# A change to a kernel

A Trainium2 kernel in raw Bass. Each change is traced through the code before it is run; then its result is given, and at the end why.

## The inputs

The reference program's inputs, by name, type and shape:

~~~text
L0_attn_u: float32 [8, 512, 256]
L0_attn_in_proj_w: float32 [1552, 256]
L0_attn_conv_w: float32 [1024, 1, 4]
L0_attn_conv_b: float32 [1024]
L0_attn_dt_bias: float32 [8]
L0_attn_A_log: float32 [8]
L0_attn_D: float32 [8]
L0_attn_fc_D_w: float32 [8, 512]
L0_attn_norm_w: float32 [512]
L0_attn_out_proj_w: float32 [256, 512]
L0_ffn_Wr: float32 [256, 8]
L0_ffn_br: float32 [8]
L0_ffn_W1: float32 [8, 256, 1024]
L0_ffn_b1: float32 [8, 1024]
L0_ffn_W2: float32 [8, 1024, 256]
L0_ffn_b2: float32 [8, 256]
L1_attn_Wq: float32 [256, 256]
L1_attn_Wk: float32 [256, 256]
L1_attn_Wv: float32 [256, 256]
L1_attn_Wo: float32 [256, 256]
L1_attn_W_down_kv: float32 [256, 64]
L1_attn_W_up_k: float32 [64, 256]
L1_attn_W_up_v: float32 [64, 256]
L1_ffn_router_w: float32 [8, 256]
L1_ffn_router_b: float32 [8]
L1_ffn_experts_inter: float32 [7, 256, 1024]
L1_ffn_experts_out: float32 [7, 1024, 256]
~~~

## The kernel

This version passes the check below. Parts that the changes do not touch are left out, as marked.

~~~python
from contextlib import ExitStack
import concourse.bass as bass
from concourse import mybir
F32 = mybir.dt.float32
I32 = mybir.dt.int32
BF16 = mybir.dt.bfloat16
ALU = mybir.AluOpType
ACT = mybir.ActivationFunctionType
AX_X = mybir.AxisListType.X
P = 128
D = 256
KD = D // P
BATCH, SEQ = 8, 512
TOK = BATCH * SEQ
NT = TOK // P
CPB = SEQ // P
# ... lines 17 to 21 left out
DI = 512
# ... lines 23 to 25 left out
CONV = DI + 4 * DS
# ... lines 27 to 31 left out
CAP = TOK // NE
# ... lines 33 to 35 left out
LAT = 64
CLAMP = 10000.0
DECAY = 0.01 * 0.01
class Space:
# ... lines 40 to 51 left out
    def sb(self, name, shape, dt=F32):
        return self.mem.enter_context(self.nc.sbuf_tensor(f"{self.name}_{name}", shape, dt))
    def psum(self, name, shape, dt=F32):
        return self.mem.enter_context(self.nc.psum_tensor(f"{self.name}_{name}", shape, dt))
    def sem(self, name):
        self.sems.append(self.nc.alloc_semaphore(name=f"{self.name}_{name}"))
        return self.sems[-1]
class Chain:
    def __init__(self, eng, sem, turn=0, per_turn=0, start=0):
        self.eng, self.sem, self.base, self.n, self.per_turn = eng, sem, turn * per_turn + start, 0, per_turn
    def link(self, ins):
        self.n += 1
        ins.then_inc(self.sem, 1)
    def wait(self):
        self.eng.wait_ge(self.sem, self.base + self.n)
    def step(self, ins):
        self.link(ins)
        self.wait()
# ... lines 70 to 77 left out
    C.before = kept.enter_context(nc.sbuf_tensor("before", [P, P], F32))
    C.after = kept.enter_context(nc.sbuf_tensor("after", [P, P], F32))
# ... lines 80 to 97 left out
def normalise(nc, C, name, x_d, w_d, width, logits, xn_all, xT_d, merge=None):
    G = 2
    TURNS = BATCH // G
    KEEPS = 2 if merge else 1
    with Space(nc, name) as s:
        x = s.sb("x", [P, G, CPB, D])
        xn = s.sb("xn", [P, G, CPB, D])
        xT = s.sb("xT", [P, G, KD, SEQ])
# ... lines 106 to 113 left out
        psL = [s.psum(f"psL{g}", [P, CPB, width]) for g in range(G)]
        w_in = s.sem("w_in")
# ... lines 116 to 132 left out
        with nc.Block() as block:
            @block.sync
            def _(sp):
                sp.dma_start(w[:], w_d.rearrange("(k p) n -> p k n", p=P)).then_inc(w_in, 16)
                for i in range(TURNS):
# ... lines 138 to 143 left out
                    for g in range(G):
# ... lines 145 to 148 left out
                        sp.dma_start(xn_all[:, bass.ds((i * G + g) * CPB, CPB), :], xn[:, g]).then_inc(xn_kept[g], 16)
# ... lines 150 to 152 left out
                        sp.dma_start(xT_d[:, bass.ds((i * G + g) * SEQ, SEQ)].rearrange("(k p) t -> p k t", p=P),
                                     xT[:, g]).then_inc(xT_kept[g], 16)
# ... lines 155 to 160 left out
            def _(dve):
                n_links = CPB + 5
                with dve.Fori(0, TURNS) as i:
                    c = Chain(dve, chain, i, G * n_links)
                    for g in range(G):
                        dve.wait_ge(x_in[g], (i + 1) * 16)
                        if merge:
                            dve.wait_ge(gathered[g], (i + 1) * CPB * 16)
                            for t in range(CPB):
                                at = (i * G + g) * CPB + t
                                nc.vector.scalar_tensor_tensor(
                                    out=x[:, g, t], in0=got[:, g, t],
                                    scalar=merge[3][:, bass.ds(at, 1)], in1=x[:, g, t],
                                    op0=ALU.mult, op1=ALU.add).then_inc(merged, 1)
# ... lines 175 to 189 left out
                        nc.vector.scalar_tensor_tensor(
                            out=var[:, g], in0=spread[:, g], scalar=1.0 / D, in1=diff[:, g],
                            op0=ALU.mult, op1=ALU.add).then_inc(var_ready, 1)
# ... lines 193 to 195 left out
                        for t in range(CPB):
                            nc.vector.tensor_scalar(xn[:, g, t], x[:, g, t], mean[:, g, t:t + 1], rstd[:, g, t:t + 1],
                                                    ALU.subtract, ALU.mult).then_inc(xn_ready, 1)
                    for g in range(G):
                        dve.wait_ge(logits_ready, i * G + g + 1)
                        nc.vector.tensor_copy(logits[:, bass.ds((i * G + g) * CPB, CPB), :], psL[g][:]).then_inc(logits_kept, 1)
                    c.end()
                dve.wait_ge(logits_kept, BATCH)
# ... lines 204 to 232 left out
            def _(pe):
                pe.wait_ge(w_in, 16)
# ... lines 235 to 252 left out
            def _(act):
                with act.Fori(0, TURNS) as i:
                    for g in range(G):
                        act.wait_ge(xT_kept[g], i * 16)
                        act.wait_ge(logits_ready, i * G)
                        for k in range(KD):
                            act.wait_ge(turned, (i * G + g) * KD + k + 1)
                            nc.scalar.copy(xT[:, g, k], psT[g * KD + k][:]).then_inc(xT_ready, 1)
# ... lines 261 to 272 left out
def route(nc, C, name, logits, bias_bc, xn_all, xs_d, first_layer, out):
# ... lines 274 to 277 left out
    with Space(nc, name) as s:
# ... lines 279 to 304 left out
        slot = s.sb("slot", [P, NT])
# ... lines 306 to 319 left out
        with nc.Block() as block:
# ... lines 321 to 344 left out
            def _(dve):
# ... lines 346 to 358 left out
                v.tensor_tensor(lb[:], lb[:], wide(red[:]), ALU.subtract).then_inc(shifted, 1)
# ... lines 360 to 375 left out
                else:
# ... lines 377 to 379 left out
                    v.tensor_tensor(mask[:], hot[0][:], hot[1][:], ALU.add).then_inc(chosen, 1)
# ... lines 381 to 421 left out
def time_steps(nc, C, logits, dt_bias_bc, a_log_bc, dt, a):
    N2 = 2 * NH
    with Space(nc, "steps") as s:
# ... lines 425 to 439 left out
        with nc.Block() as block:
# ... lines 441 to 453 left out
            def _(dve):
# ... lines 455 to 462 left out
                v.tensor_scalar(w[:], u[:], 1.0, None, ALU.add).then_inc(w_ready, 1)
# ... lines 464 to 477 left out
def mamba(nc, C, xT_d, x_d, w, dt, a, out_d, scatter):
# ... lines 479 to 487 left out
    with Space(nc, "mamba") as s:
        w_in = s.sb("w_in", [P, KD, DI + CONV])
# ... lines 490 to 497 left out
        xT = s.sb("xT", [P, KD, SEQ])
# ... lines 499 to 527 left out
        psS = [s.psum(f"psS{j}", [P, 4, P]) for j in range(2)]
        psG = s.psum("psG", [P, 512])
        psY = s.psum("psY", [P, DI])
        psO = [s.psum(f"psO{d}", [P, DI]) for d in range(2)]
# ... lines 532 to 537 left out
        xT_in = s.sem("xT_in")
# ... lines 539 to 581 left out
        def drained(eng, i, use):
            last = use - 2
            if last < BT_AT:
                eng.wait_ge(conv_done, (i + 1) * CT)
            elif last < TAIL_AT:
                eng.wait_ge(tok_ready, i * (2 + CPB) + last - BT_AT + 1)
            elif (last - TAIL_AT) % 2 == 0:
                eng.wait_ge(yT_ready, i * CPB + (last - TAIL_AT) // 2 + 1)
            else:
                eng.wait_ge(o_ready, i * CPB + (last - TAIL_AT) // 2 + 1)
# ... lines 592 to 595 left out
        with nc.Block() as block:
            @block.sync
            def _(sp):
                sp.dma_start(w_in[:], w["in_T"].rearrange("(k p) n -> p k n", p=P)[:, :, 0:DI + CONV]).then_inc(weights_in, 16)
# ... lines 600 to 606 left out
                for i in range(BATCH):
                    if i:
                        sp.wait_ge(bank_ready, (i - 1) * USES + BT_AT)
                    sp.dma_start(xT[:], xT_d[:, i * SEQ:(i + 1) * SEQ].rearrange("(k p) t -> p k t", p=P)).then_inc(xT_in, 16)
# ... lines 611 to 614 left out
                sp.wait_ge(o_ready, BATCH * CPB)
                sp.dma_start(out_d[(BATCH - 1) * SEQ:BATCH * SEQ, :].rearrange("(c p) d -> p c d", p=P), o[:]).then_inc(out_stored, 16)
                sp.wait_ge(out_stored, BATCH * 16)
            @block.tensor
            def _(pe):
# ... lines 620 to 623 left out
                def conv(i, n):
                    m = ORDER[n]
                    if n == 0:
                        pe.wait_ge(xT_in, (i + 1) * 16)
# ... lines 628 to 634 left out
                    for k in range(KD):
                        mm = nc.tensor.matmul(psC[n % 4], w_in[:, k, DI + m * P:DI + (m + 1) * P], xT[:, k],
                                              start=(k == 0), stop=(k == KD - 1))
                    mm.then_inc(conv_made, 1)
                def turn(i, ahead):
                    for n in range(2, CT):
                        conv(i, n)
                    for t in range(CPB):
# ... lines 643 to 646 left out
                        for k in range(KD):
                            mm = nc.tensor.matmul(psO[t % 2][:], xT[:, k, t * P:(t + 1) * P], w_in[:, k, 0:DI],
# ... lines 649 to 757 left out
                with pe.Fori(0, BATCH - 1) as b:
                    turn(b, True)
                turn(BATCH - 1, False)
            @block.scalar
            def _(act):
                act.wait_ge(weights_in, 8 * 16)
                with act.Fori(0, BATCH) as i:
# ... lines 765 to 794 left out
                    for d in range(2):
                        act.wait_ge(bank_ready, i * USES + BT_AT + d + 1)
                        act.wait_ge(grown, i * 6)
                        nc.scalar.copy(Bl[:, d], psA[(BT_AT + d) % 2][:].rearrange("p (t n) -> p t n", t=CPB)).then_inc(tok_ready, 1)
                    for t in range(CPB):
# ... lines 800 to 802 left out
                        nc.scalar.copy(xl[:, t], psA[(XT_AT + t) % 2][:]).then_inc(tok_ready, 1)
                    def tail(t):
# ... lines 805 to 816 left out
                        nc.scalar.copy(yT[:, t % 2], psA[(TAIL_AT + 2 * t) % 2][:].rearrange("p (m t) -> p m t", m=DI // P)).then_inc(yT_ready, 1)
# ... lines 818 to 830 left out
            def _(pool):
# ... lines 832 to 834 left out
                with pool.Fori(0, BATCH) as i:
# ... lines 836 to 881 left out
            def _(dve):
# ... lines 883 to 888 left out
                with dve.Fori(0, BATCH) as i:
# ... lines 890 to 892 left out
                    for d in range(2):
                        v.tensor_copy(dtb[:, d], dt[:, bass.ds(i * CPB, CPB), d * NH:(d + 1) * NH])
                        cp = v.tensor_copy(ab[:, d], a[:, bass.ds(i * CPB, CPB), d * NH:(d + 1) * NH])
                    cp.then_inc(ab_ready, 1)
                    for n in range(0, CT, 2):
                        dve.wait_ge(tap0, i * CT + n + 2)
                        for j in range(1, TAPS):
                            for q in (n, n + 1):
                                ins = v.scalar_tensor_tensor(
                                    out=acc[:, q % 4, j:SEQ], in0=psC[q % 4][:, 0:SEQ - j],
                                    scalar=taps[:, ORDER[q], TAPS - 1 - j:TAPS - j], in1=acc[:, q % 4, j:SEQ],
                                    op0=ALU.mult, op1=ALU.add)
                                if j < TAPS - 1:
                                    c.link(ins)
                                else:
                                    ins.then_inc(conv_done, 1)
# ... lines 909 to 916 left out
                    v.tensor_tensor(near[:], xc[:, 0:DI // P, 0:SEQ], xc[:, 0:DI // P, 2:2 + SEQ], ALU.add).then_inc(near_ready, 1)
                    dve.wait_ge(fd_done, i + 1)
                    dve.wait_ge(xfd_ready, i * CPB)
                    v.tensor_tensor(fd[:], fd_ps, d_bc[:].unsqueeze(1).to_broadcast([P, CPB, NH]), ALU.add).then_inc(fd_ready, 1)
                    def grow(k):
                        for d in range(2):
# ... lines 923 to 931 left out
                            if k:
                                v.tensor_tensor(state[:, d, to], scaled[:, d], psO[d][:], ALU.add).then_inc(state_ready, 1)
                            else:
                                v.tensor_copy(state[:, d, to], psO[d][:]).then_inc(state_ready, 1)
                    def decays(u):
                        t, d = u // 2, u % 2
                        if d == 0:
                            dve.wait_ge(g_ready, i * CPB + t + 1)
                            dve.wait_ge(L_ready, i * U + u)
                            for e in range(2):
                                ins = v.tensor_tensor(Gm[:, e], gT[:, e], tri[e][:], ALU.mult)
                            ins.then_inc(gm_ready, 1)
# ... lines 944 to 954 left out
                    def finish(t):
# ... lines 956 to 964 left out
                        v.tensor_tensor(y[:, b], psY[:], xfd[:, b], ALU.add).then_inc(y_read, 1)
                        dve.wait_ge(y_read, i * CPB + t + 1)
                        dve.wait_ge(off_scaled, i * 6 + [1, 3, 5, 6][t])
                        if 0 < t < CPB - 1:
                            c.step(v.tensor_tensor(yo[:, 0], yo[:, 0], yo[:, 1], ALU.add))
                        v.tensor_tensor(y[:, b], y[:, b], yo[:, 1 if t == 0 else 0], ALU.add).then_inc(summed, 1)
                        dve.wait_ge(summed, i * CPB + t + 1)
                        v.tensor_tensor(y[:, b], y[:, b], zs[:, t], ALU.mult).then_inc(gated, 1)
                    def outputs(t):
# ... lines 974 to 978 left out
                        v.scalar_tensor_tensor(out=o[:, t], in0=psA[(TAIL_AT + 1) % 2][:, 0:D], scalar=rstd[:, t:t + 1],
                                               in1=x[:, t], op0=ALU.mult, op1=ALU.add).then_inc(o_ready, 1)
# ... lines 981 to 998 left out
def one_expert_each(nc, C, w1_d, b1_bc, w2_d, b2_bc, tile_expert, xs_d, ys_d):
# ... lines 1000 to 1003 left out
    with Space(nc, "ffn0") as s:
# ... lines 1005 to 1009 left out
        xT = s.sb("xT", [P, 2, KD, P])
# ... lines 1011 to 1013 left out
        psX = s.psum("psX", [P, KD, P])
        psH = [s.psum(f"psH{j}", [P, HALF]) for j in range(4)]
        psT = [s.psum(f"psT{j}", [P, 4, P]) for j in range(2)]
        psY = s.psum("psY", [P, D])
# ... lines 1018 to 1030 left out
        def pairs(eng, first, last, step):
            n = (last - first) // 2
            with eng.Fori(0, n) as i:
# ... lines 1034 to 1037 left out
        with nc.Block() as block:
# ... lines 1039 to 1052 left out
            def _(pool):
                def load(e):
                    pool.dma_start(w1[:, e * W1N:(e + 1) * W1N].rearrange("p (k n) -> p k n", k=KD),
                                   w1_d[e].rearrange("(k p) n -> p k n", p=P)).then_inc(loaded[e], 16)
                    pool.dma_start(b1[:, e * DFF:(e + 1) * DFF], b1_bc[:, e * DFF:(e + 1) * DFF]).then_inc(loaded[e], 16)
                    pool.dma_start(w2[:, e * W2N:(e + 1) * W2N].rearrange("p (k n) -> p k n", k=FT),
                                   w2_d[e].rearrange("(k p) n -> p k n", p=P)).then_inc(loaded[e], 16)
                    pool.dma_start(b2[:, e * D:(e + 1) * D], b2_bc[:, e * D:(e + 1) * D]).then_inc(loaded[e], 16)
                load(0)
                for e in range(NE):
                    pool.wait_ge(loaded[e], 4 * 16)
                    if e + 1 < NE:
                        load(e + 1)
                    nc.gpsimd.memset(marked[:, e:e + 1], 0.0).then_inc(experts_in, 1)
            @block.tensor
            def _(pe):
                def turn_x(j, b):
                    pe.wait_ge(xs_in[b], ((j - b) // 2 + 1) * 16 if isinstance(j, int) else (j - b) * 8 + 16)
# ... lines 1071 to 1074 left out
                def up(j, b):
                    at = nc.tensor.value_load(tile_expert[0:1, bass.ds(j, 1)], min_val=0, max_val=NE - 1)
                    pe.wait_ge(experts_in, at + 1)
                    pe.wait_ge(xT_ready, j + 1)
                    if not isinstance(j, int) or j >= 2:
                        pe.wait_ge(h_ready, (j - 1) * 2)
                    for hf in range(2):
                        for k in range(KD):
                            mm = nc.tensor.matmul(psH[2 * b + hf][:], xT[:, b, k],
                                                  w1[:, bass.ds(at * W1N + (k * DFF + hf * HALF), HALF)],
# ... lines 1085 to 1093 left out
                def down(j, b):
                    at = nc.tensor.value_load(tile_expert[0:1, bass.ds(j, 1)], min_val=0, max_val=NE - 1)
                    pe.wait_ge(hT_ready, j * 2 + 2)
                    pe.wait_ge(y_ready, j)
                    for f in range(FT):
                        mm = nc.tensor.matmul(psY[:], hT[:, b, f], w2[:, bass.ds(at * W2N + f * D, D)],
# ... lines 1100 to 1106 left out
                def step(j, b):
                    turn_x(j + 1, 1 - b)
                    up(j + 1, 1 - b)
                    turn_h(j, b)
                    down(j - 1, 1 - b)
# ... lines 1112 to 1116 left out
            def _(act):
                def x_out(j, b):
                    act.wait_ge(x_turned, j + 1)
                    if not isinstance(j, int) or j >= 2:
                        act.wait_ge(up_done, (j - 1) * 2)
                    nc.scalar.copy(xT[:, b], psX[:]).then_inc(xT_ready, 1)
                def relu(j, b):
                    if not isinstance(j, int) or j >= 2:
# ... lines 1125 to 1131 left out
                def step(j, b):
                    x_out(j + 1, 1 - b)
                    relu(j, b)
# ... lines 1135 to 1137 left out
            def _(dve):
                v = nc.vector
                def hidden(j, b):
                    at = v.value_load(tile_expert[0:1, bass.ds(j, 1)], min_val=0, max_val=NE - 1)
                    if not isinstance(j, int) or j >= 2:
                        dve.wait_ge(h_turned, (j - 1) * 2)
                    for hf in range(2):
                        dve.wait_ge(up_done, j * 2 + hf + 1)
                        v.tensor_tensor(h[:, b, hf * HALF:(hf + 1) * HALF], psH[2 * b + hf][:],
                                        b1[:, bass.ds(at * DFF + hf * HALF, HALF)], ALU.add).then_inc(h_ready, 1)
                def result(j, b):
                    at = v.value_load(tile_expert[0:1, bass.ds(j, 1)], min_val=0, max_val=NE - 1)
                    dve.wait_ge(down_done, j + 1)
                    if not isinstance(j, int) or j >= 2:
                        dve.wait_ge(y_stored[b], (j - b) * 8)
                    v.tensor_tensor(y[:, b], psY[:], b2[:, bass.ds(at * D, D)], ALU.add).then_inc(y_ready, 1)
                hidden(0, 0)
                hidden(1, 1)
                def step(j, b):
                    hidden(j + 1, 1 - b)
                    result(j - 1, 1 - b)
# ... lines 1159 to 1161 left out
def full_experts(nc, C, w1_d, w2_d, xs_d, ys_d):
    RT = CAP // P
    with Space(nc, "ffn1") as s:
# ... lines 1165 to 1167 left out
        xT = s.sb("xT", [P, 2, KD, CAP])
        hT = s.sb("hT", [P, FT, CAP])
        y = s.sb("y", [P, RT, D])
        psX = [s.psum(f"psX{k}", [P, CAP]) for k in range(KD)]
        psH = [s.psum(f"psH{j}", [P, CAP]) for j in range(4)]
        psY = [s.psum(f"psY{j}", [P, D]) for j in range(2)]
        w_in = [s.sem(f"w_in{b}") for b in range(2)]
# ... lines 1175 to 1183 left out
        def all_experts(eng, step):
            with eng.Fori(0, N // 2) as i:
# ... lines 1186 to 1188 left out
        with nc.Block() as block:
            @block.sync
            def _(sp):
                for e in range(N):
# ... lines 1193 to 1196 left out
                    sp.dma_start(w1[:, b], w1_d[e].rearrange("(k p) n -> p k n", p=P)).then_inc(w_in[b], 16)
                    sp.dma_start(w2[:, b], w2_d[e].rearrange("(k p) n -> p k n", p=P)).then_inc(w_in[b], 16)
            @block.tensor
            def _(pe):
                def step(e, b):
                    turn = (e - b) * 8 + 16
                    pe.wait_ge(xs_in[b], turn)
                    for k in range(KD):
                        pe.wait_ge(xT_ready, e * KD)
                        for t in range(RT):
                            mm = nc.tensor.transpose(psX[k][:, t * P:(t + 1) * P], xs[:, b, t, k * P:(k + 1) * P], C.ident[:])
                        mm.then_inc(x_turned, 1)
                    pe.wait_ge(w_in[b], turn * 2)
                    pe.wait_ge(xT_ready, (e + 1) * KD)
                    for f in range(FT):
                        pe.wait_ge(hT_ready, e * FT + max(f - 3, 0))
                        for k in range(KD):
                            mm = nc.tensor.matmul(psH[f % 4][:], w1[:, b, k, f * P:(f + 1) * P], xT[:, b, k],
                                                  start=(k == 0), stop=(k == KD - 1))
                        mm.then_inc(up_done, 1)
                    for t in range(RT):
                        pe.wait_ge(hT_ready, (e + 1) * FT)
                        pe.wait_ge(y_ready, e * RT + max(t - 1, 0))
                        for f in range(FT):
                            mm = nc.tensor.matmul(psY[t % 2][:], hT[:, f, t * P:(t + 1) * P], w2[:, b, f],
                                                  start=(f == 0), stop=(f == FT - 1))
                        mm.then_inc(down_done, 1)
                all_experts(pe, step)
            @block.scalar
            def _(act):
                def step(e, b):
                    for k in range(KD):
                        act.wait_ge(x_turned, e * KD + k + 1)
                        act.wait_ge(up_done, e * FT)
                        nc.scalar.copy(xT[:, b, k], psX[k][:]).then_inc(xT_ready, 1)
                    for f in range(FT):
                        act.wait_ge(up_done, e * FT + f + 1)
                        act.wait_ge(down_done, e * RT)
                        nc.scalar.activation(hT[:, f], psH[f % 4][:], ACT.Relu).then_inc(hT_ready, 1)
                all_experts(act, step)
            @block.vector
            def _(dve):
                def step(e, b):
                    for t in range(RT):
                        dve.wait_ge(down_done, e * RT + t + 1)
                        if t == 0:
                            dve.wait_ge(y_stored, e * 16)
                        nc.vector.tensor_copy(y[:, t], psY[t % 2][:]).then_inc(y_ready, 1)
                all_experts(dve, step)
            @block.gpsimd
            def _(pool):
                for e in range(N):
                    pool.wait_ge(y_ready, (e + 1) * RT)
                    pool.dma_start(ys_d[e * CAP:(e + 1) * CAP, :].rearrange("(t p) d -> p t d", p=P), y[:]).then_inc(y_stored, 16)
                pool.wait_ge(y_stored, N * 16)
PAIRS = [(0, 0), (0, 1), (1, 0), (1, 1), (0, 2), (2, 0), (1, 2), (2, 1)]
# ... lines 1253 to 1277 stand in the diff
        v_ready = s.sem("v_ready")
        made = [s.sem(f"made{j}") for j in range(2)]
        taken = [s.sem(f"taken{j}") for j in range(2)]
        high = [s.sem(f"high{j}") for j in range(2)]
        rest_ready = [s.sem(f"rest_ready{j}") for j in range(2)]
        mid = [s.sem(f"mid{j}") for j in range(2)]
# ... lines 1284 to 1422 stand in the diff
                scatter.finish(pool, scattered)
def attend(nc, C, qp_d, kp_d, v_flat, wo_d, x_d, xn_d, ys_d, choice, out_d):
    QUAD = 4
    GROUPS = AH // QUAD
    STRIP = P // QUAD
    PER_G = QUAD * CPB
    PER_B = AH * CPB
    N = BATCH * PER_B
    NG = BATCH * GROUPS
    SCORE, CLIP, FADE, EXP, MIX = 12, 10, 8, 3, 4
    NCL, NP, NPT = 12, 6, 8
    TERMS = 3
    def place(n):
        b, r = divmod(n, PER_B)
        g, r = divmod(r, PER_G)
        t, j = divmod(r, QUAD)
        return b, g, t, j
    def shared_uses():
        uses = {}
        for n in range(-SCORE, N + PER_G + 24):
            if 0 <= n < N:
                uses["turn", n] = len(uses)
# ... lines 1445 to 1447 left out
            if 0 <= b < BATCH and r in (0, 2, 4, 6):
                uses["out", b * CPB + r // 2] = len(uses)
        return uses
    with Space(nc, "att") as s:
        wo = s.sb("wo", [P, GROUPS, D])
# ... lines 1453 to 1470 left out
        psS = [s.psum(f"psS{j}", [P, 2, SEQ]) for j in range(2)]
        psT = [s.psum(f"psT{j}", [P, SEQ]) for j in range(2)]
        psO = [s.psum(f"psO{j}", [P, SEQ]) for j in range(2)]
# ... lines 1474 to 1507 left out
        def drained(eng, kind, i):
            u = use_of[kind, i] - 2
            if u >= 0:
                was, k = use_at[u]
                eng.wait_ge(ends[was], k + 1)
        with nc.Block() as block:
            @block.sync
            def _(sp):
                sp.wait_ge(cleared_wo, 2)
                for j in range(QUAD):
                    sp.dma_start(wo[STRIP * j:STRIP * j + HW, :, :],
                                 wo_d.rearrange("(g j e) n -> j e g n", j=QUAD, e=HW)[j]).then_inc(wo_in, 16)
                for b in range(BATCH + 1):
                    if b < BATCH:
                        if b >= 2:
                            sp.wait_ge(scored, (b - 1) * PER_B // 2)
                        for j, (qa, kb) in enumerate(PAIRS):
                            for dst, src, part in ((qs, qp_d, qa), (ks, kp_d, kb)):
                                sp.dma_start(dst[HW * j:HW * (j + 1), b % 2],
                                             src[b, part].rearrange("(h e) t -> e h t", e=HW)).then_inc(stacked[b % 2], 16)
# ... lines 1528 to 1530 left out
                    if b < BATCH:
# ... lines 1532 to 1535 left out
                sp.wait_ge(out_stored, BATCH * 16)
            @block.gpsimd
            def _(pool):
                nc.gpsimd.memset(wo[:], 0.0).then_inc(cleared_wo, 1)
# ... lines 1540 to 1542 left out
                for b in range(BATCH):
# ... lines 1544 to 1547 left out
                    for k in range(2):
                        for t in range(CPB):
                            at = b * CPB + t
                            nc.gpsimd.indirect_dma_start(
                                out=got[:, k, t, :], out_offset=None, in_=ys_d,
                                in_offset=bass.IndirectOffsetOnAxis(ap=choice.slot[k][:, at:at + 1], axis=0),
# ... lines 1554 to 1563 left out
                    for n, (rows_of, factor) in enumerate(terms):
# ... lines 1565 to 1567 left out
                        nc.gpsimd.tensor_tensor(res[:], res[:], rows_of, ALU.add).then_inc(added, 1)
            @block.tensor
            def _(pe):
# ... lines 1571 to 1590 left out
                def mix(q, k):
                    b, g, t, _ = place(q * QUAD)
                    of = b * GROUPS + g
                    if k == 0:
                        pe.wait_ge(pT_ready, (q + 1) * QUAD)
                        if t == 0 and of >= 2:
                            pe.wait_ge(oT_ready, of - 1)
                        if q == 0:
                            pe.wait_ge(cleared_wo, 2)
                    for j in range(QUAD):
                        at = (b * CPB + k) * D + (g * QUAD + j) * HW
                        mm = nc.tensor.matmul(psO[of % 2][STRIP * j:STRIP * (j + 1), t * P:(t + 1) * P],
# ... lines 1603 to 1614 left out
                def project_out(b, t):
                    pe.wait_ge(oT_ready, (b + 1) * GROUPS)
                    drained(pe, "out", b * CPB + t)
                    for g in range(GROUPS):
                        mm = nc.tensor.matmul(bank_of("out", b * CPB + t)[:, 0:D], oT[:, g, t * P:(t + 1) * P], wo[:, g],
# ... lines 1620 to 1622 left out
                for n in range(-SCORE, N + PER_G + 24):
# ... lines 1624 to 1633 left out
                    if 0 <= b < BATCH and r in (0, 2, 4, 6):
                        project_out(b, r // 2)
            @block.scalar
            def _(act):
# ... lines 1638 to 1647 left out
                def copy(n):
                    act.wait_ge(turned, n + 1)
                    if n >= NPT:
                        act.wait_ge(mixed, (n - NPT) // QUAD + 1)
                    nc.scalar.copy(pT[:, n % NPT], bank_of("turn", n)[:].rearrange("p (k q) -> p k q", k=CPB)).then_inc(pT_ready, 1)
                def copy_spread(g):
# ... lines 1654 to 1656 left out
                    nc.scalar.copy(spread[:, g % 2], bank_of("spread", g)[:]).then_inc(spread_ready, 1)
                act.wait_ge(dist_ready, 1)
                nc.scalar.activation(decay[:], prob[:, 0:CPB], ACT.Exp, scale=-DECAY).then_inc(decay_ready, 1)
                for n in range(-SCORE, N + PER_G + 24):
                    if 0 <= n + EXP < N:
                        exp(n + EXP)
                    if 0 <= n < N:
                        copy(n)
# ... lines 1665 to 1667 left out
            def _(dve):
# ... lines 1669 to 1705 left out
                def result(b, t):
# ... lines 1707 to 1711 left out
                    v.tensor_tensor(out[:, t], bank_of("out", b * CPB + t)[:, 0:D], res[:, t], ALU.add).then_inc(out_ready, 1)
# ... lines 1713 to 1719 left out
                for n in range(-SCORE, N + PER_G + 24):
# ... lines 1721 to 1733 left out
                    if 0 <= b < BATCH and r in (0, 2, 4, 6):
                        result(b, r // 2)
def build(nc, a, out_d):
# ... lines 1737 to 1742 left out
    qp_d, kp_d = (dram(n, (BATCH, 3, D, SEQ), BF16) for n in ("q_parts", "k_parts"))
    N2 = 2 * NH
    with ExitStack() as kept:
# ... lines 1746 to 1750 left out
        choice0.slot = [keep(kept, "slot0", [P, NT], I32)]
# ... lines 1752 to 1764 left out
        choice1.slot = [keep(kept, f"slot1{k}", [P, NT], I32) for k in range(2)]
        choice1.weight = [keep(kept, f"weight1{k}", [P, NT]) for k in range(2)]
        choice1.passed = keep(kept, "passed", [P, NT])
        v_flat = keep(kept, "v_all", [P, NT * D + HW])
        v_all = v_flat[:, 0:NT * D].rearrange("p (t d) -> p t d", t=NT)
        with ExitStack() as mem:
# ... lines 1771 to 1775 left out
            project(nc, C, xnT1_d, a, qp_d, kp_d, v_all, scatter1)
        full_experts(nc, C, a["inter"], a["outer"], xs1_d, ys1_d)
        attend(nc, C, qp_d, kp_d, v_flat, a["wo"], x1_d, xn1_d, ys1_d, choice1, out_d)
def kernel(**inputs):
    import concourse.bacc as bacc
    import numpy as np
    from concourse.bass_utils import run_bass_kernel_spmd
    g = {n: np.asarray(x) for n, x in inputs.items()}
    def rows(x):
        return np.ascontiguousarray(np.broadcast_to(x.reshape(1, -1), (P, x.size)))
    def column(x):
        return np.ascontiguousarray(x.reshape(-1, P).T)
    in_T = np.ascontiguousarray(g["L0_attn_in_proj_w"].T)
    arrays = {
        "u": g["L0_attn_u"].reshape(TOK, D),
        "router_dt": np.ascontiguousarray(np.concatenate([g["L0_ffn_Wr"], in_T[:, DI + CONV:]], axis=1)),
        "in_T": in_T,
        "out_T": np.ascontiguousarray(g["L0_attn_out_proj_w"].T),
        "norm_col": column(g["L0_attn_norm_w"]),
        "fcd_T": np.ascontiguousarray(g["L0_attn_fc_D_w"].T),
        "taps": np.ascontiguousarray(g["L0_attn_conv_w"].reshape(CT, P, TAPS).transpose(1, 0, 2)),
        "conv_b": column(g["L0_attn_conv_b"]),
        "d_bc": rows(g["L0_attn_D"]),
        "d_col": column(np.repeat(g["L0_attn_D"], HD)),
        "dt_bias_bc": rows(np.concatenate([g["L0_attn_dt_bias"]] * 2)),
        "a_log_bc": rows(np.concatenate([g["L0_attn_A_log"]] * 2)),
# ... lines 1802 to 1808 stand in the diff
        "inter": g["L1_ffn_experts_inter"], "outer": g["L1_ffn_experts_out"],
    }
    nc = bacc.Bacc("TRN2", target_bir_lowering=False, num_devices=1)
    a = {n: nc.dram_tensor(f"in_{n}", x.shape, mybir.dt.from_np(x.dtype), kind="ExternalInput").ap()
         for n, x in arrays.items()}
    out_d = nc.dram_tensor("out", (TOK, D), F32, kind="ExternalOutput").ap()
    build(nc, a, out_d)
    done = run_bass_kernel_spmd(nc, [{f"in_{n}": x for n, x in arrays.items()}], core_ids=[0])
    return done.results[0]["out"].reshape(BATCH, SEQ, D)
~~~

## The check

Each version is built for the chip and then run in the instruction-level simulator with its race detector on. The run must end, and the outputs must be finite and agree with the reference within bounds. A version can fail by a data race, a semaphore race, a deadlock, NaN or inf, wrong values, a read of memory that it has not written, or a refusal by the build. The simulator fills memory that was never written with NaN and refuses most reads of bytes that still belong to an earlier tile.

## Change 1, to the kernel above

~~~diff
--- before.py
+++ after.py
@@ -1253,25 +1253,26 @@
 def project(nc, C, xT_d, w, qp_d, kp_d, v_all, scatter):
     with Space(nc, "proj") as s:
         wq = s.sb("wq", [P, KD, D])
-        wk = s.sb("wk", [P, KD, D])
-        wv = s.sb("wv", [P, KD, D])
+        wkT = s.sb("wkT", [P, KD, D])
+        wvT = s.sb("wvT", [P, KD, D])
         wd = s.sb("wd", [P, KD, LAT])
         wuk = s.sb("wuk", [LAT, D])
         wuv = s.sb("wuv", [LAT, D])
+        wkv = s.sb("wkv", [P, KD, LAT])
         xT = s.sb("xT", [P, 2, KD, SEQ])
-        kvT = s.sb("kvT", [P, KD, SEQ])
-        latT = s.sb("latT", [LAT, SEQ])
+        latT = s.sb("latT", [LAT, 2, SEQ])
         qk = s.sb("qk", [P, 2, 2, KD, SEQ])
         rest = s.sb("rest", [P, 2, 2, KD, SEQ])
         parts = s.sb("parts", [P, 2, 2, 3, KD, SEQ], BF16)
         psQK = [[s.psum(f"ps{n}{m}", [P, SEQ]) for m in range(KD)] for n in "QK"]
-        psKV = [s.psum(f"psKV{m}", [P, SEQ]) for m in range(KD)]
-        psL = s.psum("psL", [P, SEQ])
-        psV = s.psum("psV", [P, 2, D])
+        psL = [s.psum(f"psL{b}", [P, SEQ]) for b in range(2)]
+        psV = [s.psum(f"psV{g}", [P, 2, D]) for g in range(2)]
         w_in = s.sem("w_in")
+        kvd_in = s.sem("kvd_in")
+        joined = s.sem("joined")
+        wkv_made = s.sem("wkv_made")
+        wkv_ready = s.sem("wkv_ready")
         xT_in = [s.sem(f"xT_in{b}") for b in range(2)]
-        kv_done = s.sem("kv_done")
-        kv_ready = s.sem("kv_ready")
         lat_done = s.sem("lat_done")
         lat_ready = s.sem("lat_ready")
         v_done = s.sem("v_done")
@@ -1284,139 +1285,145 @@
         low = [s.sem(f"low{j}") for j in range(2)]
         scattered = s.sem("scattered")
         stored = [[s.sem(f"stored{j}{b}") for b in range(2)] for j in range(2)]
-        def steps(eng, step):
-            step(0, 0, True, False)
-            step(1, 1, True, True)
-            with eng.Fori(1, BATCH // 2) as i:
-                step(i * 2, 0, True, True)
-                step(i * 2 + 1, 1, True, True)
-            step(BATCH, 0, False, True)
+        Q, K = 0, 1
         with nc.Block() as block:
             @block.sync
             def _(sp):
                 def load(b):
                     sp.dma_start(xT[:, b % 2], xT_d[:, b * SEQ:(b + 1) * SEQ].rearrange("(k p) t -> p k t", p=P)).then_inc(xT_in[b % 2], 16)
+                def store(j, b):
+                    sp.wait_ge(low[j], b + 1)
+                    sp.dma_start((qp_d, kp_d)[j][b].rearrange("a (m p) t -> p (a m) t", p=P),
+                                 parts[:, j, b % 2].rearrange("p a m t -> p (a m) t")).then_inc(stored[j][b % 2], 16)
+                for dst, src in ((wkT, w["wkT"]), (wvT, w["wvT"]), (wd, w["wd"])):
+                    sp.dma_start(dst[:], src.rearrange("(k p) n -> p k n", p=P)).then_inc(kvd_in, 16)
+                load(0)
                 sp.dma_start(wq[:], w["wq"].rearrange("(k p) n -> p k n", p=P)).then_inc(w_in, 16)
-                load(0)
-                for dst, src in ((wk, w["wk"]), (wv, w["wv"]), (wd, w["wd"])):
-                    sp.dma_start(dst[:], src.rearrange("(k p) n -> p k n", p=P)).then_inc(w_in, 16)
                 sp.dma_start(wuk[:], w["wuk"]).then_inc(w_in, 16)
                 sp.dma_start(wuv[:], w["wuv"]).then_inc(w_in, 16)
                 load(1)
                 for b in range(BATCH + 1):
-                    for j, dst, of in ((0, qp_d, b), (1, kp_d, b - 1)):
-                        if 0 <= of < BATCH:
-                            sp.wait_ge(low[j], of + 1)
-                            sp.dma_start(dst[of].rearrange("a (m p) t -> p (a m) t", p=P),
-                                         parts[:, j, of % 2].rearrange("p a m t -> p (a m) t")).then_inc(stored[j][of % 2], 16)
-                    if b + 2 < BATCH:
-                        sp.wait_ge(made[0], b + 1)
-                        sp.wait_ge(kv_done, (b + 1) * KD)
-                        load(b + 2)
+                    if b + 1 < BATCH and b:
+                        sp.wait_ge(made[Q], b)
+                        load(b + 1)
+                    if b:
+                        store(Q, b - 1)
+                        store(K, b - 1)
                 for j in range(2):
                     for slot in range(2):
                         sp.wait_ge(stored[j][slot], BATCH // 2 * 16)
             @block.tensor
             def _(pe):
-                pe.wait_ge(w_in, 6 * 16)
-                def step(b, slot, new, old):
-                    if new:
-                        pe.wait_ge(xT_in[slot], (b - slot) * 8 + 16)
-                        pe.wait_ge(taken[0], b)
-                        for m in range(KD):
-                            for k in range(KD):
-                                mm = nc.tensor.matmul(psQK[0][m][:], wq[:, k, m * P:(m + 1) * P], xT[:, slot, k],
-                                                      start=(k == 0), stop=(k == KD - 1))
-                        mm.then_inc(made[0], 1)
-                        pe.wait_ge(kv_ready, b * KD)
-                        for m in range(KD):
-                            for n, ww in enumerate((wk, wv)):
-                                for k in range(KD):
-                                    mm = nc.tensor.matmul(psKV[m][:], ww[:, k, m * P:(m + 1) * P], xT[:, slot, k],
-                                                          start=(n == 0 and k == 0), stop=(n == 1 and k == KD - 1))
-                            mm.then_inc(kv_done, 1)
-                    if old:
-                        pe.wait_ge(lat_ready, b)
-                        pe.wait_ge(taken[1], b - 1)
-                        for m in range(KD):
-                            mm = nc.tensor.matmul(psQK[1][m][:], wuk[:, m * P:(m + 1) * P], latT[:], start=True, stop=True)
-                        mm.then_inc(made[1], 1)
-                        for g in range(2):
-                            pe.wait_ge(v_ready, (b - 1) * 2 + g)
-                            for t in range(2):
-                                mm = nc.tensor.matmul(psV[:, t], latT[:, (2 * g + t) * P:(2 * g + t + 1) * P], wuv[:], start=True, stop=True)
-                            mm.then_inc(v_done, 1)
-                    if new:
-                        pe.wait_ge(kv_ready, (b + 1) * KD)
-                        pe.wait_ge(lat_ready, b)
+                def latent(b):
+                    pe.wait_ge(xT_in[b % 2], (b // 2 + 1) * 16)
+                    if b >= 2:
+                        pe.wait_ge(lat_ready, b - 1)
+                    for k in range(KD):
+                        mm = nc.tensor.matmul(psL[b % 2][0:LAT, :], wkv[:, k], xT[:, b % 2, k], start=(k == 0), stop=(k == KD - 1))
+                    mm.then_inc(lat_done, 1)
+                def queries(b):
+                    pe.wait_ge(taken[Q], b)
+                    for m in range(KD):
                         for k in range(KD):
-                            mm = nc.tensor.matmul(psL[0:LAT, :], wd[:, k], kvT[:, k], start=(k == 0), stop=(k == KD - 1))
-                        mm.then_inc(lat_done, 1)
-                steps(pe, step)
+                            mm = nc.tensor.matmul(psQK[Q][m][:], wq[:, k, m * P:(m + 1) * P], xT[:, b % 2, k],
+                                                  start=(k == 0), stop=(k == KD - 1))
+                    mm.then_inc(made[Q], 1)
+                def keys(b):
+                    pe.wait_ge(lat_ready, b + 1)
+                    pe.wait_ge(taken[K], b)
+                    for m in range(KD):
+                        mm = nc.tensor.matmul(psQK[K][m][:], wuk[:, m * P:(m + 1) * P], latT[:, b % 2], start=True, stop=True)
+                    mm.then_inc(made[K], 1)
+                def values(b):
+                    for g in range(2):
+                        pe.wait_ge(v_ready, max(2 * b + g - 1, 0))
+                        for t in range(2):
+                            mm = nc.tensor.matmul(psV[g][:, t], latT[:, b % 2, (2 * g + t) * P:(2 * g + t + 1) * P], wuv[:], start=True, stop=True)
+                        mm.then_inc(v_done, 1)
+                pe.wait_ge(joined, 1)
+                pe.wait_ge(kvd_in, 3 * 16)
+                for k in range(KD):
+                    for m in range(KD):
+                        mm = nc.tensor.matmul(psV[0][:, 0, k * LAT:(k + 1) * LAT], wkT[:, m, k * P:(k + 1) * P], wd[:, m],
+                                              start=(m == 0), stop=(m == KD - 1))
+                mm.then_inc(wkv_made, 1)
+                pe.wait_ge(wkv_ready, 1)
+                latent(0)
+                pe.wait_ge(w_in, 3 * 16)
+                for b in range(BATCH):
+                    queries(b)
+                    keys(b)
+                    if b + 1 < BATCH:
+                        latent(b + 1)
+                    values(b)
             @block.scalar
             def _(act):
-                def take_high(j, b, slot):
+                def take_latent(b):
+                    act.wait_ge(lat_done, b + 1)
+                    if b >= 2:
+                        act.wait_ge(v_done, (b - 1) * 2)
+                    nc.scalar.copy(latT[:, b % 2], psL[b % 2][0:LAT, :]).then_inc(lat_ready, 1)
+                def take_high(j, b):
                     act.wait_ge(taken[j], b + 1)
-                    act.wait_ge(stored[j][slot], (b - slot) * 8)
-                    nc.scalar.copy(parts[:, j, slot, 0], qk[:, j, slot]).then_inc(high[j], 1)
-                def take_mid(j, b, slot):
+                    if b >= 2:
+                        act.wait_ge(stored[j][b % 2], b // 2 * 16)
+                    nc.scalar.copy(parts[:, j, b % 2, 0], qk[:, j, b % 2]).then_inc(high[j], 1)
+                def take_mid(j, b):
                     act.wait_ge(rest_ready[j], b + 1)
-                    nc.scalar.copy(parts[:, j, slot, 1], rest[:, j, slot]).then_inc(mid[j], 1)
+                    nc.scalar.copy(parts[:, j, b % 2, 1], rest[:, j, b % 2]).then_inc(mid[j], 1)
                 def keep_v(b, g):
                     act.wait_ge(v_done, b * 2 + g + 1)
-                    nc.scalar.copy(v_all[:, bass.ds(b * CPB + 2 * g, 2), :], psV[:]).then_inc(v_ready, 1)
-                def step(b, slot, new, old):
-                    if new:
-                        take_high(0, b, slot)
-                        for m in range(KD):
-                            act.wait_ge(kv_done, b * KD + m + 1)
-                            act.wait_ge(lat_done, b)
-                            nc.scalar.copy(kvT[:, m], psKV[m][:]).then_inc(kv_ready, 1)
-                    if old:
-                        for g in range(2):
-                            keep_v(b - 1, g)
-                        take_high(1, b - 1, 1 - slot)
-                    if new:
-                        act.wait_ge(lat_done, b + 1)
-                        act.wait_ge(v_done, b * 2)
-                        nc.scalar.copy(latT[:], psL[0:LAT, :]).then_inc(lat_ready, 1)
-                        take_mid(0, b, slot)
-                    if old:
-                        take_mid(1, b - 1, 1 - slot)
-                steps(act, step)
+                    nc.scalar.copy(v_all[:, b * CPB + 2 * g:b * CPB + 2 * g + 2, :], psV[g][:]).then_inc(v_ready, 1)
+                take_latent(0)
+                for b in range(BATCH + 1):
+                    if b < BATCH:
+                        take_high(Q, b)
+                        if b + 1 < BATCH:
+                            take_latent(b + 1)
+                    if b:
+                        take_mid(K, b - 1)
+                    if b < BATCH:
+                        keep_v(b, 0)
+                        keep_v(b, 1)
+                        take_high(K, b)
+                        take_mid(Q, b)
             @block.vector
             def _(dve):
                 v = nc.vector
-                def take(j, b, slot):
+                def take(j, b):
                     dve.wait_ge(made[j], b + 1)
-                    if not isinstance(b, int) or b > 1:
+                    if b >= 2:
                         dve.wait_ge(rest_ready[j], b - 1)
                         dve.wait_ge(high[j], b - 1)
                     for m in range(KD):
-                        ins = v.tensor_scalar(qk[:, j, slot, m], psQK[j][m][:], (1.0 / 16.0, 1.0)[j], None, ALU.mult)
+                        ins = v.tensor_scalar(qk[:, j, b % 2, m], psQK[j][m][:], (1.0 / 16.0, 1.0)[j], None, ALU.mult)
                     ins.then_inc(taken[j], 1)
-                def subtract(j, b, slot):
+                def subtract(j, b):
                     dve.wait_ge(taken[j], b + 1)
                     dve.wait_ge(high[j], b + 1)
-                    if not isinstance(b, int) or b > 1:
+                    if b >= 2:
                         dve.wait_ge(mid[j], b - 1)
                         dve.wait_ge(low[j], b - 1)
-                    v.tensor_tensor(rest[:, j, slot], qk[:, j, slot], parts[:, j, slot, 0], ALU.subtract).then_inc(rest_ready[j], 1)
-                def take_low(j, b, slot):
+                    v.tensor_tensor(rest[:, j, b % 2], qk[:, j, b % 2], parts[:, j, b % 2, 0], ALU.subtract).then_inc(rest_ready[j], 1)
+                def take_low(j, b):
+                    dve.wait_ge(rest_ready[j], b + 1)
                     dve.wait_ge(mid[j], b + 1)
-                    v.tensor_tensor(parts[:, j, slot, 2], rest[:, j, slot], parts[:, j, slot, 1], ALU.subtract).then_inc(low[j], 1)
-                def step(b, slot, new, old):
-                    if new:
-                        take(0, b, slot)
-                        subtract(0, b, slot)
-                    if old:
-                        take(1, b - 1, 1 - slot)
-                        subtract(1, b - 1, 1 - slot)
-                    if new:
-                        take_low(0, b, slot)
-                    if old:
-                        take_low(1, b - 1, 1 - slot)
-                steps(dve, step)
+                    v.tensor_tensor(parts[:, j, b % 2, 2], rest[:, j, b % 2], parts[:, j, b % 2, 1], ALU.subtract).then_inc(low[j], 1)
+                dve.wait_ge(kvd_in, 3 * 16)
+                v.tensor_tensor(wkT[:], wkT[:], wvT[:], ALU.add).then_inc(joined, 1)
+                dve.wait_ge(wkv_made, 1)
+                v.tensor_copy(wkv[:].rearrange("p k n -> p (k n)"), psV[0][:, 0, 0:KD * LAT]).then_inc(wkv_ready, 1)
+                for b in range(BATCH + 1):
+                    if b < BATCH:
+                        take(Q, b)
+                    if b:
+                        subtract(K, b - 1)
+                        take_low(Q, b - 1)
+                    if b < BATCH:
+                        take(K, b)
+                        subtract(Q, b)
+                    if b:
+                        take_low(K, b - 1)
             @block.gpsimd
             def _(pool):
                 scatter.start(nc, scattered)
@@ -1802,7 +1809,8 @@
         "br_bc": rows(g["L0_ffn_br"]),
         "w1": g["L0_ffn_W1"], "b1_bc": rows(g["L0_ffn_b1"]),
         "w2": g["L0_ffn_W2"], "b2_bc": rows(g["L0_ffn_b2"]),
-        "wq": g["L1_attn_Wq"], "wk": g["L1_attn_Wk"], "wv": g["L1_attn_Wv"], "wo": g["L1_attn_Wo"],
+        "wq": g["L1_attn_Wq"], "wkT": np.ascontiguousarray(g["L1_attn_Wk"].T),
+        "wvT": np.ascontiguousarray(g["L1_attn_Wv"].T), "wo": g["L1_attn_Wo"],
         "wd": g["L1_attn_W_down_kv"], "wuk": g["L1_attn_W_up_k"], "wuv": g["L1_attn_W_up_v"],
         "router1": np.ascontiguousarray(g["L1_ffn_router_w"].T),
         "br1_bc": rows(g["L1_ffn_router_b"]),
~~~

### Trace

1. The diff, in order.
- Buffers: `wk`, `wv` become `wkT`, `wvT`; `wkv` is new; `kvT` goes; `latT` gains two slots. PSUM: `psKV` goes, and `psL` and `psV` become two each.
- Semaphores: `kv_done`, `kv_ready` go; `kvd_in`, `joined`, `wkv_made`, `wkv_ready` arrive.
- `steps` and its `Fori` become unrolled loops over b.
- SP: new load order, a `store` helper, loads of b+1.
- PE: `latent`, `queries`, `keys`, `values`, plus a prologue that forms `wkv`.
- ACT and DVE: reordered, with prologue work on DVE.
- Host: `wkT`, `wvT` are passed transposed.

2. Space. PSUM: `psQK` 4 banks, `psL` 2 (SEQ fp32 = 2 KiB each), `psV` 2 ([2,256] fp32 = 2 KiB each), so 8 of 8. SBUF per partition: -4 KiB for `kvT`, +2 KiB for `latT`, +0.5 KiB for `wkv`; it shrinks.

3. Algebra of the prologue. Does `wkT[:, m, k*P:(k+1)*P]` against `wd[:, m]` give the right product? The host stores Wk.T, so partition p of block m is output column mP+p of Wk and the free index is Wk's input row. The matmul is lhsT.T @ rhs, so summing over m gives (Wk+Wv)[block k, :] @ Wd, of shape [128, 64], placed in columns k*64. `wkv[:, k]` then serves as lhsT for `xT[:, slot, k]`, giving 64 x 512. The old code formed Wd.T((Wk+Wv).T x), the same function up to fp32 rounding.

4. PSUM flags in the prologue. Both k groups lie in the bank of `psV[0]`. Group k=0 runs m=0, m=1 to its stop before k=1 starts. The Trainium skill's PSUM page says that a first matmul clears bits over the bank and not data; k=0 has no more additions, so its columns 0..63 survive. DVE reads columns 0..127, all written.

5. Prologue order. DVE waits `kvd_in` 48 (three DMAs, all of them), adds in place and increments `joined`. PE waits `joined` 1 and `kvd_in` 48, then `wkv_made`; DVE copies and increments `wkv_ready`; PE waits it before `latent(0)`. Could `values(0)` overwrite `psV[0]` while DVE reads it? The `wkv_ready` wait is earlier on PE, so no. `w_in` carries wq, wuk, wuv: 48, and PE waits `3 * 16` before their first use.

6. xT slots. `load(0)` and `load(1)` need no wait. SP b=1: `made[Q]` ≥ 1, then `load(2)` into slot 0. Its readers are `latent(0)` and `queries(0)`; latent is issued first, and the Trainium skill's TensorE page says that matmuls complete in program order, so `made[Q]`=1 covers both. Middle: b=4 waits 4 and loads 5 into slot 1, last read by queries(3). Last: b=6 loads 7. PE `latent(b)` waits (b//2+1)*16: 16, 16, 32, 32, up to 64. Each slot has one DMA in flight: load(2) comes after PE passed the wait for 16, so no wait is met by mixed increments.

7. `psL` and `latT`. `latent(2)` waits `lat_ready` ≥ 1, so ACT has drained `psL[0]`; `latent(7)` waits 6, which is take_latent(5). ACT `take_latent(2)` waits `v_done` ≥ 2: values(0) done, and keys(0) precedes it on PE. b=7 waits 12 = values(5). `keys(b)` waits `lat_ready` ≥ b+1, which also covers `values(b)`. PE reads 64 partitions on both operands.

8. `psV`. `values(b)` g waits 2b+g-1. For (1,0) that is 1, keep_v(0,0); (1,1) waits 2; (7,1) waits 14, keep_v(6,1). The preceding user of each bank is exactly that one. `keep_v` waits 2b+g+1 before reading, and stores chunks b*4+2g and the next; b=7, g=1 ends at 32 = NT.

9. `psQK`, `qk`, `rest`, `parts`. `queries(b)` and `keys(b)` wait `taken` ≥ b. `take` at b=2 overwrites `qk` slot 0 after `rest_ready` ≥ 1 and `high` ≥ 1, its two readers. `subtract(2)` waits `mid` ≥ 1 and `low` ≥ 1, the readers of `rest`. `take_low` waits `rest_ready` and `mid`, so the same-engine read after write on DVE is fenced, as `subtract` is by `taken`. `take_high(2)` waits `stored` 16, the store of b=0; b=6 waits 48 and b=7 waits 48, the stores of 1, 3, 5. Do `take_mid` and `take_low` write `parts` before that store ends? `take_mid(j,b)` follows `take_high(j,b)` on ACT, and `take_low` follows `mid`, so both inherit the wait. The store itself waits `low` ≥ b+1, whose producer waited on `mid`, which follows `high`.

10. Can the four orders block one another? PE: L0 Q0 K0 L1 V0 Q1 K1 L2 V1. ACT: lat0, highQ0, lat1, v0, highK0, midQ0, then highQ1, lat2, midK0, v1, highK1, midQ1. DVE: Q0, K0, subQ0, then Q1, subK0, lowQ0, K1, subQ1, lowK0.
- lat1 needs PE L1, after K0, which needs lat0 and `taken[K]` 0. Free.
- subQ0 needs highQ0; midQ0 needs subQ0. subK0 needs highK0, which needs only DVE K0. Free.
- lat2 needs L2: Q1 (`taken[Q]` 1), K1 (`taken[K]` 1, lat1) and load(2) at SP b=1, before its stores. Free.
- lowK0 needs midK0, after lat2. SP then stores K0 and at b=2 loads 3; L3 needs load 3, and lat3 on ACT comes after midK0. No loop.
- highQ2 needs the store of Q0 (SP b=1), from lowQ0, which needs midQ0 in ACT's b=0. V2 needs v_ready 3, in ACT's b=1.
- Tail: ACT b=8 does midK7; DVE b=8 does subK7, lowQ7, lowK7; SP b=8 stores both. Each needs only earlier items.

11. Ends. Final counts: `taken`, `high`, `mid`, `low`, `lat_ready` 8, each waited at 8; `stored` 64 per slot, waited by SP. `v_ready` 16 is never waited inside the block, leaving its visibility to the block's end; the old PE waited at most 15. The code of `Space` exit is left out.

12. Operands. ACT and DVE write SBUF and read fp32 PSUM, DVE with one PSUM input each; no operand goes to GpSimd. Names: `w["wkT"]`, `w["wvT"]` match the host dictionary, and the printed lines show no other use of `wk` or `wv`.

13. Forecast: no fault was found. The riskiest new access is the reuse of `psV[0]` by `values(0)` after the prologue, closed by `pe.wait_ge(wkv_ready, 1)`; next is the two-slot `latT`, closed by `act.wait_ge(v_done, (b - 1) * 2)`. The version should pass.

Verdict before the run: it passes the check (chance of passing: 88 in 100).

### Result

The version passed the check. It also gave the right result on a Trainium2 chip.

## Why change 1 passed

A near version failed with a semaphore race:

~~~text
SemaphoreRace: DVE (I-4546) waits for semaphore $100 proj_w_in >= 48, which can be met by SP (I-4196) (incremented it to 16), SP (I-4197) (incremented it to 32), SP (I-4198) (incremented it to 48) and also by SP (I-4200) (incremented it to 64), SP (I-4201) (incremented it to 80), SP (I-4202) (incremented it to 96): on hardware the wait may pass after either.
~~~

From that version to this one:

~~~diff
--- before.py
+++ after.py
@@ -1269,4 +1269,5 @@
         psV = [s.psum(f"psV{g}", [P, 2, D]) for g in range(2)]
         w_in = s.sem("w_in")
+        kvd_in = s.sem("kvd_in")
         joined = s.sem("joined")
         wkv_made = s.sem("wkv_made")
@@ -1296,5 +1297,5 @@
                                  parts[:, j, b % 2].rearrange("p a m t -> p (a m) t")).then_inc(stored[j][b % 2], 16)
                 for dst, src in ((wkT, w["wkT"]), (wvT, w["wvT"]), (wd, w["wd"])):
-                    sp.dma_start(dst[:], src.rearrange("(k p) n -> p k n", p=P)).then_inc(w_in, 16)
+                    sp.dma_start(dst[:], src.rearrange("(k p) n -> p k n", p=P)).then_inc(kvd_in, 16)
                 load(0)
                 sp.dma_start(wq[:], w["wq"].rearrange("(k p) n -> p k n", p=P)).then_inc(w_in, 16)
@@ -1341,5 +1342,5 @@
                         mm.then_inc(v_done, 1)
                 pe.wait_ge(joined, 1)
-                pe.wait_ge(w_in, 6 * 16)
+                pe.wait_ge(kvd_in, 3 * 16)
                 for k in range(KD):
                     for m in range(KD):
@@ -1349,4 +1350,5 @@
                 pe.wait_ge(wkv_ready, 1)
                 latent(0)
+                pe.wait_ge(w_in, 3 * 16)
                 for b in range(BATCH):
                     queries(b)
@@ -1408,5 +1410,5 @@
                     dve.wait_ge(mid[j], b + 1)
                     v.tensor_tensor(parts[:, j, b % 2, 2], rest[:, j, b % 2], parts[:, j, b % 2, 1], ALU.subtract).then_inc(low[j], 1)
-                dve.wait_ge(w_in, 3 * 16)
+                dve.wait_ge(kvd_in, 3 * 16)
                 v.tensor_tensor(wkT[:], wkT[:], wvT[:], ALU.add).then_inc(joined, 1)
                 dve.wait_ge(wkv_made, 1)
~~~

The place most easily broken is the prologue's add, `v.tensor_tensor(wkT[:], wkT[:], wvT[:], ALU.add)`, which DVE must start after three of the six weight loads. In the near version all six incremented `w_in`, and DVE had `dve.wait_ge(w_in, 3 * 16)`. The message lists I-4196 to I-4198 (`wkT`, `wvT`, `wd`, by issue order) and I-4200 to I-4202 (`wq`, `wuk`, `wuv`) as increments that can meet that 48.

The rule comes from the message, and the Trainium skill's DMA page gives the ground: a DMA's engines finish independently, so with DMAs sharing a semaphore in flight, early increments of a later one can fill the count before an earlier one has landed. The add could then read a partly loaded `wkT` or `wvT`; that outcome on a chip was not run.

Here `kvd_in` receives exactly three DMAs, 48 in all, and both DVE and PE wait 48, its full total. `w_in` keeps the other three and `pe.wait_ge(w_in, 3 * 16)` is again the full total. The near PE wait, `6 * 16`, was already a full total and was not blamed. The kernel before the change waited only `6 * 16` on six DMAs, so no partial count existed.

The trace in hindsight. The forecast was right. Step 5 decided it: `kvd_in` 48 is "three DMAs, all of them", and `w_in` 48 likewise covers its three. Step 13 ranked the `psV[0]` reuse and `latT` as riskiest, not this split.

Step 10 is false in one phrase: "highK0, which needs only DVE K0". On ACT's queue it stands behind `take_latent(1)` and `keep_v(0, 0)`, `keep_v(0, 1)`, so it also needs PE's `latent(1)` and `values(0)`. Those wait on load(1), `lat_ready` 1 and `v_ready` 0, so no cycle follows.

Step 11 left `Space` exit open as unprinted; the passing run shows no fault from it in this kernel.

To carry over. When a change makes one engine start after only some of the DMAs on a semaphore, add up every increment on it that is ordered neither after the wait nor after the increments that the wait counts: a wait below that total proves nothing about which DMAs landed, so the early group needs its own semaphore, or the later DMAs must be ordered after the wait or after the early group's increments.
